# A change to a kernel

A Trainium2 kernel in raw Bass. Each change is traced through the code before it is run; then its result is given, and at the end why.

## The inputs

From the reference program:

~~~python
kernel_name = 'mk_recurrent_d1_jaxref_r8_23be85'
~~~

The reference program's inputs, by name, type and shape:

~~~text
L0_attn_hidden_states: float32 [2, 1024, 512]
L0_attn_w_qkv: float32 [1536, 512]
L0_attn_q_ln_w: float32 [512]
L0_attn_q_ln_b: float32 [512]
L0_attn_k_ln_w: float32 [512]
L0_attn_k_ln_b: float32 [512]
L0_attn_w_out: float32 [512, 512]
L0_ffn_lora_A: float32 [8, 16, 512]
L0_ffn_lora_B: float32 [8, 512, 16]
L0_ffn_W: float32 [512, 512]
L0_ffn_bias: float32 [512]
L0_ffn_lora_weights: float32 [8]
~~~

## The kernel

This version passes the check below. Parts that the changes do not touch are left out, as marked.

~~~python
from contextlib import ExitStack
import concourse.bass as bass
from concourse import mybir
F32 = mybir.dt.float32
F32R = mybir.dt.float32r
BF16 = mybir.dt.bfloat16
ALU = mybir.AluOpType
ACT = mybir.ActivationFunctionType
AX = mybir.AxisListType
P = 128
B, S, D = 2, 1024, 512
H = 32
HD = D // H
DC = D // P
TILES = B * S // P
GT = 4
GROUPS = TILES // GT
SB = S // P
# ... lines 19 to 22 left out
QH = 4
QUADS = B * H // QH
BUFS = 3
# ... lines 26 to 34 left out
CW = 512
MASKED = -1e30
TB = 4
# ... lines 38 to 62 left out
HEAD = 5
TURN_R, NRED = 19, NMAX + 1
FIRST, LAST = QUADS, 0
def slot_at(r):
    i = HEAD + r - (r > TURN_R)
    return 1 + i // NMAX, i % NMAX
# ... lines 69 to 75 stand in the diff
def spread():
    out, done = [], 0
    for unit in SLOTS:
        for n in unit:
            out.append(range(done, done + n))
            done += n
    assert done == NRED
    return out
SPREAD = spread()
def rows_quad(c, end):
    r = slot_of_end(end)
    return slot_at(r)[0] - all(r not in SPREAD[k] for k in range(2 * ROWS_U[c]))
ROWS_U = [2, 9]
ROWS_Q = [rows_quad(c, end) for c, end in enumerate((END0, END1))]
assert ROWS_Q == [1, 1]
assert ROWS_U[0] != ROWS_U[1]
HEAD_ROWS = 0
# ... lines 93 to 98 stand in the diff
    at = 0
    for u in range(NU):
        for c in range(2):
            if ROWS_U[c] == u:
                rows_at[c], owner[at] = at, ("exp", n_exp)
                at, n_exp = at + 1, n_exp + 1
        for j in range(2):
# ... lines 106 to 110 left out
            for r in SPREAD[2 * u + j]:
                red_at[r] = at
                for g in range(2):
                    owner[at] = ("red", 2 * r + g)
                    at += 1
    return exp_at, rows_at, red_at, owner, n_exp
EXP_AT, ROWS_AT, RED_AT, OWNER, FULL_E = places()
PLACES = -(-len(OWNER) // RING) * RING
# ... lines 119 to 121 left out
def has_place(left, at):
    if at not in OWNER:
        return False
    kind, number = OWNER[at]
    if kind == "red":
        return has_slot(left, number // 2)
    if at in ROWS_AT.values():
        return has_rows(left, 0 if ROWS_AT[0] == at else 1)
    return has_unit(left, max(u for (u, j), first in EXP_AT.items() if first <= at))
def count(left, kind, at=PLACES):
    return sum(OWNER[x][0] == kind for x in range(at) if has_place(left, x))
def exp_base(n, left):
    if left == FIRST:
        return HEAD_ROWS
    if left == LAST:
        return HEAD_ROWS + count(FIRST, "exp") + (QUADS - 2) * FULL_E + count(1, "exp") + FULL_E - count(2, "exp")
    return n * FULL_E + HEAD_ROWS + count(FIRST, "exp")
def red_base(n, left):
    if left == FIRST:
        return HEAD
    if left == LAST:
        return HEAD + (QUADS - 1) * NRED + count(1, "red") // 2
    return (n + 1) * NRED + HEAD
# ... lines 145 to 150 left out
assert count(BUFS, "exp") == FULL_E == count(2, "exp") and count(2, "red") == 2 * NRED
assert all(has_place(FIRST, at) for at in range(PLACES - 2 * RING, PLACES) if at in OWNER)
def build(nc, x_in, w_qkv, q_w, q_b, k_w, k_b, w_out, lora_a, lora_b, ffn_w, ffn_bias, lora_w, alibi, out):
    with ExitStack() as ctx:
        sem = lambda name: ctx.enter_context(nc.semaphore(name))
        sb = lambda name, shape, dt: ctx.enter_context(nc.sbuf_tensor(name, shape, dt))
        scratch = {(t, part): nc.dram_tensor(f"{t}{part + 1}_scratch", [B, D, S], F32R, kind="Internal").ap()
                   for t in "qk" for part in range(2)}
        alibi_r = nc.dram_tensor("alibi_scratch", [2, H, N_ALIBI, S], F32R, kind="Internal").ap()
        psum = ctx.enter_context(nc.psum_tensor("psum", [P, 8, 512], F32))
        bank = [psum[:, i, :] for i in range(8)]
        v_all = sb("v_all", [P, QUADS, SB, QH * HD], F32)
        z_all = sb("z_all", [P, TILES, D], F32)
        ident = sb("ident", [P, P], F32)
        mask_q = [sb(f"mask_q{i}", [P, 2 * P], BF16) for i in range(2)]
        mask_k = [sb(f"mask_k{i}", [P, 2, 2 * P], BF16) for i in range(2)]
# ... lines 167 to 170 left out
        turner = Turner(nc, sem, sb, [bank[6], bank[7]], ident, scratch)
        quad_in = QuadLoads(sem, scratch, alibi, alibi_r, ones, low)
        project_stage(nc, sem, bank, turner, quad_in, v_all, z_all, ident, mask_q, mask_k, qT0, kT0, ones,
                      x_in, w_qkv, q_w, q_b, k_w, k_b, lora_a, lora_b, ffn_w, ffn_bias, lora_w)
        attn = v_all
        at = [turner.full[i][:, :, :].rearrange("p a t -> p (a t)") for i in range(2)]
        staged = sem("staged")
        av = attn[:, :, :, :].rearrange("p (b m) k f -> p b m k f", b=B)
        def stage(pool, n, i, t):
            pool.tensor_copy(at[t % 2].rearrange("p (m f) -> p m f", f=QH * HD),
                             av[:, bass.ds((i >> 1) % B, 1), :, bass.ds((i % 2) * TB + t, 1), :]
                             .rearrange("p a m k f -> p (a m k) f")).then_inc(staged, 1)
        qT = [qT0] + [sb(f"qT{i}", [P, 2, S], F32R) for i in range(1, BUFS)]
        kT = [kT0] + [sb(f"kT{i}", [P, 2, S], F32R) for i in range(1, BUFS)]
# ... lines 185 to 192 stand in the diff
    def __init__(self, nc, sem, sb, qk_bank, ident, scratch):
        self.nc, self.qk_bank, self.ident, self.scratch = nc, qk_bank, ident, scratch
        self.qk = [sb(f"qk{i}", [P, 2, 2, D], F32) for i in range(2)]
        self.full = [sb(f"full{i}", [P, 2, 2 * P], F32) for i in range(2)]
        self.part = [[sb(f"part{x + 1}_{i}", [P, 2, 2 * P], F32R) for i in range(2)] for x in range(2)]
        self.ln = sb("ln", [P, 4, DC], F32)
# ... lines 199 to 204 left out
    def tensor(self, pe, n, par, k, pair):
        pe.wait_ge(self.qk_norm, (n >> 2) * 2 + 2)
        pe.wait_ge(self.qk_full, 2 * n - 2 + self.FULL0)
        for x in range(2):
            c = 2 * (k % 2) + x
            for t in range(2):
                mm = pe.transpose(self.qk_bank[par][:, (2 * x + t) * P:(2 * x + t + 1) * P],
                                  self.qk[pair][:, k // 2, t, c * P:(c + 1) * P], self.ident[:, :])
        mm.then_inc(self.qk_turned, 1)
    def scalar(self, act, n, par, k, pair):
# ... lines 215 to 223 left out
        act.activation(self.part[0][par][:, :, :], self.full[par][:, :, :], ACT.Copy).then_inc(self.qk_hi, 1)
    def gpsimd(self, pool, n, par, k, pair):
        pool.wait_ge(self.qk_hi, n + 1)
        pool.tensor_tensor(self.part[1][par][:, :, :], self.full[par][:, :, :], self.part[0][par][:, :, :].bitcast(F32),
                           ALU.subtract).then_inc(self.qk_lo, 1)
# ... lines 229 to 289 left out
def project_stage(nc, sem, bank, turner, quad_in, v_all, z_all, ident, mask_q, mask_k, qT0, kT0, ones,
                  x_in, w_qkv, q_w, q_b, k_w, k_b, lora_a, lora_b, ffn_w, ffn_bias, lora_w):
    WG = 4
    with ExitStack() as ctx:
        sb = lambda name, shape, dt: ctx.enter_context(nc.sbuf_tensor(name, shape, dt))
        wt_hi = sb("wt_hi", [P, DC, WG * D], F32R)
        wt_lo = sb("wt_lo", [P, DC, WG * D], F32R)
        w_raw = [z_all[:, 2 * GT:3 * GT, :], z_all[:, 3 * GT:4 * GT, :]]
        w_raw += [turner.qk[i][:, :, :, :].rearrange("p a b d -> p (a b) d") for i in range(2)]
        xt = sb("xt", [P, GT, D], F32)
        xT_hi = [sb(f"xT_hi{i}", [P, DC, P], F32R) for i in range(2)]
        xT_lo = [sb(f"xT_lo{i}", [P, DC, P], F32R) for i in range(2)]
        ln_rows = sb("ln_rows", [4 * DC, P], F32)
        qk, qk_norm = turner.qk, turner.qk_norm
        bias_bc = sb("bias_bc", [P, D], F32)
        la, lbt = z_all[:, GT, :], z_all[:, GT + 1, :]
        lb = z_all[:, GT + 2, :].rearrange("p (t r) -> p t r", t=DC)
# ... lines 307 to 342 left out
        turn_bank = [bank[0], bank[1]]
        out_bank = bank[2:6]
        prep_bank = [bank[6], bank[7]] + out_bank
        xr = x_in.rearrange("b (t p) d -> (b t) p d", p=P)
        w_src = [w_qkv[g * D:(g + 1) * D, :] for g in range(3)] + [ffn_w]
        UP = turner.UP
        LORA, SMALL = 16 * (1 + DC + 1), 16 * 5
        PREP = len(prep_bank)
        vt = v_all[:, :, :, :].rearrange("p (b m) k f -> p b m k f", b=B)
# ... lines 352 to 361 left out
        with nc.Block() as block:
            @block.sync
            def _(sp):
# ... lines 365 to 371 left out
                for t in range(DC):
# ... lines 373 to 380 left out
                for i, row in enumerate((q_w, q_b, k_w, k_b)):
                    sp.dma_start(ln_rows[i * DC:(i + 1) * DC, :], row.rearrange("(c p) -> c p", p=P)).then_inc(small_in, 16)
                load_x(2)
                load_x(3)
                def body(g, first, last):
                    for t in range(GT):
# ... lines 387 to 389 left out
                        units(g, t, first, lambda *unit: turner.sync(sp, *unit))
                        if last and t == 1:
                            turner.stored(sp, SB)
                            sp.wait_ge(quad_in.alibi_in, 16)
                            quad_in.load_positions(sp, 0, qT0, kT0)
                            quad_in.load(sp, 0, 0, kT0, 1)
                            quad_in.load(sp, 0, 0, qT0, 0)
                            sp.wait_ge(quad_in.ones_set, quad_in.ROWS_SET)
                            quad_in.load_rows(sp, qT0, kT0)
                groups(sp, body)
            @block.gpsimd
            def _(pool):
                pool.memset(eps[:, :], LN_EPS).then_inc(consts, 1)
                for m, fill in ((ident, 0.0), (mask_q[0], 0.0), (mask_q[1], 0.0)):
                    pool.memset(m[:, :], fill).then_inc(consts, 1)
                for m, fill in zip(mask_k, (MASKED, 0.0)):
# ... lines 406 to 410 left out
                put(ident[:, :], 1, 0, 1.0)
                put(mask_q[0][:, :], 2, 0, 1.0)
                put(mask_q[1][:, :], 2, 0, 1.0)
                for g in range(2):
                    put(mask_k[1][:, g, :], 2, P - P * g + 1, MASKED)
                    pool.affine_select(out=mask_k[0][:, g, :], in_=mask_k[0][:, g, :], compare_op=ALU.is_ge, fill=0.0,
                                       base=P * g - P - 2, pattern=[[1, 2 * P]], channel_multiplier=-2).then_inc(consts, 1)
                pool.wait_ge(consts, 13)
                put(mask_q[0][:, :], 2, 1, 1.0)
                quad_in.convert_alibi(pool)
                pool.memset(ones[:, :], 1.0).then_inc(quad_in.ones_set, 1)
                quad_in.low_rows(pool)
                pool.sem_inc(turner.qk_lo, turner.LO0)
                for i in range(2):
                    pool.sem_inc(turner.qk_store[i], turner.STORE0)
                def body(g, first, last):
                    for t in range(GT):
                        units(g, t, first, lambda *unit: turner.gpsimd(pool, *unit))
                groups(pool, body)
            @block.scalar
            def _(act):
                act.sem_inc(turner.qk_full, turner.FULL0)
                def weights_hi(g):
                    for n in range(g * DC, (g + 1) * DC):
                        act.wait_ge(w_turned, n + 1)
                        act.activation(wt_hi[:, n % DC, g * D:(g + 1) * D], prep_bank[n % PREP][:, :], ACT.Copy).then_inc(w_hi_done, 1)
# ... lines 437 to 439 left out
                def x_split(n, par):
                    act.wait_ge(x_turned, n + 1)
                    act.activation(xT_hi[par][:, :, :], turn_bank[par][:, :].rearrange("p (c t) -> p c t", c=DC),
                                   ACT.Copy).then_inc(x_hi, 1)
# ... lines 444 to 452 left out
                def body(g, first, last):
                    for t in range(GT):
# ... lines 455 to 458 left out
                        units(g, t, first, lambda *unit: turner.scalar(act, *unit))
# ... lines 460 to 465 left out
            def _(pe):
                pe.wait_ge(consts, 14)
                def turn_weights(n):
                    g, dc = n // DC, n % DC
# ... lines 470 to 474 left out
                    if g < 3:
                        for t in range(4):
                            mm = pe.transpose(dst[:, t * P:(t + 1) * P], w_raw[g][:, t, dc * P:(dc + 1) * P], ident[:, :])
                    else:
                        pe.wait_ge(lbt_ready, 1)
                        pe.matmul(dst[:, :], la[:, dc * P:(dc + 1) * P], lbt[:, :], start=True, stop=False)
                        for t in range(4):
                            mm = pe.matmul(dst[:, t * P:(t + 1) * P], w_raw[g][:, t, dc * P:(dc + 1) * P], ident[:, :],
                                           start=False, stop=(t == 3))
                    mm.then_inc(w_turned, 1)
                def turn_x(n, t):
                    pe.wait_ge(x_norm, n + 1)
                    for c in range(DC):
                        mm = pe.transpose(turn_bank[t % 2][:, c * P:(c + 1) * P], xt[:, t, c * P:(c + 1) * P], ident[:, :])
                    mm.then_inc(x_turned, 1)
                def project(n, t, which, signal):
                    wcols = slice(which * D, (which + 1) * D)
                    terms = [(xT_hi, wt_hi), (xT_hi, wt_lo), (xT_lo, wt_hi)]
                    for j, (a, w) in enumerate(terms):
                        for c in range(DC):
                            mm = pe.matmul(out_bank[which], a[t % 2][:, c, :], w[:, c, wcols],
                                           start=(j == 0 and c == 0), stop=(j == 2 and c == DC - 1))
                    mm.then_inc(signal, 1)
                for n in range(2 * DC):
                    turn_weights(n)
                pe.wait_ge(lb_scaled, 1)
                for t in range(DC):
                    mm = pe.transpose(turn_bank[1][:, t * P:(t + 1) * P], lb[:, t, :], ident[:, :])
                mm.then_inc(lb_turned, 1)
                for n in range(2 * DC, 3 * DC):
                    turn_weights(n)
                turn_x(0, 0)
                for n in range(3 * DC, WG * DC):
# ... lines 508 to 510 left out
                pe.transpose(turn_bank[1][:, 0:4 * DC], ln_rows[:, :], ident[0:4 * DC, 0:4 * DC]).then_inc(ln_turned, 1)
                pe.wait_ge(w_lo_done, WG * DC)
                def body(g, first, last):
                    for t in range(GT):
# ... lines 515 to 521 left out
                        if todo:
                            turner.tensor(pe, *todo[0])
                        pe.wait_ge(qk_clip, 2 * n + 2)
                        project(n, t, 1, k_out)
                        if todo:
                            turner.tensor(pe, *todo[1])
# ... lines 528 to 535 left out
            def _(v):
                v.sem_inc(qk_clip, 2)
                v.sem_inc(v_done, 1)
                v.sem_inc(z_done, 1)
# ... lines 540 to 545 left out
                def stats(slot, src, base):
                    chain(v.bn_stats(st[:, slot, :], src), base)
                    v.sem_inc(waited, 1)
                    return v.bn_aggr(mv[:, slot, :], st[:, slot, :])
# ... lines 550 to 552 left out
                def x_normalise(n, t, base):
                    v.wait_ge(x_sd, n + 1)
                    chain(v.reciprocal(rs[:, 2:3], sd[:, 2:3]), base)
                    v.tensor_scalar(xt[:, t, :], xt[:, t, :], mv[:, 2, 0:1], rs[:, 2:3], ALU.subtract, ALU.mult).then_inc(x_norm, 1)
                def x_split(n, par):
                    v.wait_ge(x_hi, n + 1)
                    v.tensor_tensor(xT_lo[par][:, :, :], turn_bank[par][:, :].rearrange("p (c t) -> p c t", c=DC),
                                    xT_hi[par][:, :, :].bitcast(F32), ALU.subtract).then_inc(x_lo, 1)
                def weights_lo(g):
                    for n in range(g * DC, (g + 1) * DC):
                        v.wait_ge(w_hi_done, n + 1)
                        v.tensor_tensor(wt_lo[:, n % DC, g * D:(g + 1) * D], prep_bank[n % PREP][:, :],
                                        wt_hi[:, n % DC, g * D:(g + 1) * D].bitcast(F32), ALU.subtract).then_inc(w_lo_done, 1)
# ... lines 566 to 568 left out
                for t in range(DC):
                    lbv = lb[:, t, :].rearrange("p (n r) -> p n r", n=NR)
                    ins = v.tensor_tensor(lbv, lbv, lwb[:, :].unsqueeze(2).broadcast_to([P, NR, LR]), ALU.mult)
# ... lines 572 to 575 left out
                v.tensor_scalar(lbt[:, :], turn_bank[1][:, :], LORA_SCALE, None, ALU.mult).then_inc(lbt_ready, 1)
# ... lines 577 to 580 left out
                for i, scale in enumerate((HD ** -0.5, 1.0)):
                    ins = v.tensor_scalar(turner.ln[:, 2 * i:2 * i + 2, :],
                                          turn_bank[1][:, 2 * i * DC:2 * (i + 1) * DC].rearrange("p (a c) -> p a c", c=DC),
                                          scale, None, ALU.mult)
# ... lines 585 to 587 left out
                def body(g, first, last):
                    for t in range(GT):
# ... lines 590 to 613 left out
                        chain(v.reciprocal(rs[:, 0:2], sd[:, 0:2]), base)
                        for i in range(2):
                            ins = v.tensor_scalar(pair[:, i, t % 2, :], pair[:, i, t % 2, :], mv[:, i, 0:1], rs[:, i:i + 1],
                                                  ALU.subtract, ALU.mult)
                        ins.then_inc(qk_norm, 1)
                        v.wait_ge(z_out, n + 1)
# ... lines 620 to 626 stand in the diff
        prob = [sb(f"prob{i}", [P, QH, CW], F32) for i in range(NPROB)]
        oT = [sb(f"oT{i}", [P, CW], F32) for i in range(2)]
        top = sb("top", [P, 2, 2, SB + 4], F32)
        mcol = [sb(f"mcol{i}", [P, 2, 2, 2, 4], F32R) for i in range(2)]
        mrow = [sb(f"mrow{i}", [32, P], F32) for i in range(2)]
        inv = sb("inv", [P, 2 * 4, QH], F32)
        warm = sb("warm", [P, 1], F32)
        wo_raw = turner.qk[0][:, :, :, :].rearrange("p a b d -> p (a b) d")
        ring, out_t = bank[0:RING], bank[RING]
        loaded, LOADS, LOADED0 = quad_in.loaded, quad_in.SEM, quad_in.POSITIONS
        v_filled = sem("v_filled")
        v_copied = sem("v_copied")
        red_out = [sem(f"red_out{g}") for g in range(2)]
        red_done = sem("red_done")
# ... lines 641 to 653 left out
        wo_hi_done = sem("wo_hi_done")
# ... lines 655 to 657 left out
        HRING = RING - 1
# ... lines 659 to 669 left out
        def exp_number(n, left, at):
            return exp_base(n, left) + count(left, "exp", at)
        with nc.Block() as block:
            @block.sync
            def _(sp):
                def send_rows(s, c):
                    for g in range(2):
                        for p in range(2):
                            r = HALF * g + R_MAX
                            j = 16 * g + 8 * p
                            sp.dma_start(qT[s][r:r + 2, p, c * CW:(c + 1) * CW].bitcast(F32).rearrange("x (b t) -> x b t", t=P),
                                         mrow[c][j:j + 8, :]).then_inc(m_in[c], 16)
                for k in range(2):
                    turner.sync(sp, *turner.last_pair(k))
                quad_in.load_positions(sp, 1, qT[1], kT[1])
                quad_in.load(sp, 1, 1, kT[1], 1)
                quad_in.load(sp, 1, 1, qT[1], 0)
                for k in range(2, turner.UP):
                    turner.sync(sp, *turner.last_pair(k))
# ... lines 689 to 691 left out
                def step(n, s, i, left):
                    new = (s + 2) % BUFS
                    if 2 <= left < FIRST:
                        sp.wait_ge(exp_done, exp_base(n, left) + 1)
                        sp.sem_inc(seen, 1)
                        quad_in.load(sp, n + 2, new, qT[new], 0)
                    for c in sorted(range(2), key=lambda c: ROWS_U[c]):
                        if has_rows(left, c):
                            sp.wait_ge(exp_done, exp_number(n, left, ROWS_AT[c]) + 1)
                            send_rows((s + ROWS_Q[c]) % BUFS, c)
                        if left == FIRST and c == 0:
                            for k in range(1, BUFS):
                                quad_in.load_rows(sp, qT[k], kT[k])
                    if left == FIRST:
# ... lines 706 to 712 stand in the diff
                        sp.sem_inc(seen, 1)
                        quad_in.load(sp, n + BUFS, s, kT[s], 1)
                steps(sp, step)
                sp.wait_ge(m_in[0], ROWS_SEM * QUADS + ROWS0)
                sp.wait_ge(m_in[1], ROWS_SEM * QUADS + ROWS0)
            @block.gpsimd
            def _(pool):
                for c in range(2):
                    pool.sem_inc(m_in[c], ROWS0)
                for k in range(2):
                    turner.gpsimd(pool, *turner.last_pair(k))
                for i in range(BUFS):
                    pool.memset(vq[i][:, :, :, :], 1.0).then_inc(v_filled, 1)
                pool.wait_ge(v_filled, BUFS)
                def copy_v(n, s):
                    pool.tensor_copy(vq[s][:, :, :, 0:HD], v_all[:, bass.ds(n, 1), :, :]
                                     .rearrange("p a k (h d) -> p (a k) h d", h=QH)).then_inc(v_copied, 1)
# ... lines 730 to 735 stand in the diff
                        copy_v(n + 1, (s + 1) % BUFS)
                    for u in range(NU):
                        if has_unit(left, u) and is_diag(u):
                            pool.wait_ge(exp_done, exp_number(n, left, EXP_AT[u, unit_pairs(u) - 1]) + 2)
                            pool.sem_inc(unit_seen, 1)
# ... lines 741 to 748 stand in the diff
                def copy_rows(c, number, src):
                    act.wait_ge(rows_out, number + 1)
                    act.activation(mrow[c][:, :], src[0:32, 0:P], ACT.Copy).then_inc(exp_done, 1)
                for k in range(turner.UP):
                    turner.scalar(act, *turner.last_pair(k))
                act.activation(warm[:, :], ident[:, 0:1], ACT.Exp)
                if HEAD_ROWS:
                    copy_rows(0, 0, ring[2 * HEAD % HRING])
# ... lines 757 to 768 stand in the diff
                            if u == ROWS_U[c] and has_rows(left, c):
                                act.wait_ge(m_in[c], (n + ROWS_Q[c]) * ROWS_SEM + ROWS0)
                                copy_rows(c, 2 * n + 2 + HEAD_ROWS + (ROWS_U[c] > ROWS_U[1 - c]), ring[ROWS_AT[c] % RING])
                        if has_unit(left, u):
# ... lines 773 to 780 stand in the diff
                                    if np == 2:
                                        act.activation(prob[u % NPROB][:, 2 * j + g, 0:w], src[:, 0:w], ACT.Exp).then_inc(exp_done, 1)
# ... lines 783 to 789 stand in the diff
                            take_output(n, left, NU1 - 1, 1)
                steps(act, step)
            @block.tensor
            def _(pe):
                pe.sem_inc(pv_done, PV0)
                def bank_free(n, left, at):
                    back, of = at - RING, left
                    while True:
                        if back < 0:
                            if of == FIRST:
                                break
                            back, of = back + PLACES, of if of == BUFS else of + 1
                        elif has_place(of, back):
                            break
                        else:
                            back -= RING
                    before = n if of == left and back < at else n - 1
                    if of == FIRST and back < 0:
                        uses = [x for x in range(2 * HEAD + HEAD_ROWS) if x % HRING == at % RING]
                        if at % RING < HRING and uses:
                            if uses[-1] == 2 * HEAD:
                                pe.wait_ge(exp_done, 1)
                            else:
                                pe.wait_ge(red_done, uses[-1] + 1)
                        if at % RING == HRING:
                            pe.wait_ge(turner.qk_full, turner.UP * TILES + turner.FULL0)
                        return
                    assert before is n or left == BUFS or of == left + 1
                    kind, _ = OWNER[back]
                    if kind == "exp":
                        pe.wait_ge(exp_done, exp_base(before, of) + count(of, "exp", back) + 1)
                    else:
                        pe.wait_ge(red_done, 2 * red_base(before, of) + count(of, "red", back) + 1)
                def maxima_slot(s, pieces, banks, free):
                    qb, kc = pieces[0][1:]
                    w, n, diag = piece_cols(qb, kc), len(pieces), kc == qb // 4
                    def mask(j, g, dst, cols, start, stop):
                        rows = slice(HALF * g, HALF * (g + 1))
                        src = mask_k[j][rows, g, 2 * P - cols:2 * P]
                        if len(dst.shape) == 3:
                            src = src.unsqueeze(1).broadcast_to([HALF, n, cols])
                        return pe.matmul(dst, mask_q[j][rows, P * g:P * (g + 1)], src, start=start, stop=stop)
                    several = diag and n > 1
                    if several:
                        for j in range(2):
                            for g in range(2):
                                if j == 0:
                                    free(g)
                                mask(j, g, banks[g][:, 0:n * w].rearrange("r (n w) -> r n w", n=n), w, j == 0, False)
                    for x, (p, qb, kc) in enumerate(pieces):
                        for g in range(2):
# ... lines 841 to 843 left out
                            mm = pe.matmul(banks[g][:, x * w:(x + 1) * w], qT[s][rows, p, qb * P:(qb + 1) * P],
                                           kT[s][rows, p, kc * CW:kc * CW + w], start=not several, stop=not diag or several and x == n - 1)
                            if x == n - 1 and (several or not diag):
                                mm.then_inc(red_out[g], 1)
                    if diag and not several:
                        for j in range(2):
                            for g in range(2):
                                mm = mask(j, g, banks[g][:, w - P:w], P, False, j == 1)
                                if j == 1:
                                    mm.then_inc(red_out[g], 1)
                def exponents(n, s, left, u, j):
                    c, kb = UNITS[u]
                    q0, w = unit_cols(u)
                    np, at = unit_pairs(u), EXP_AT[u, j]
                    for k, p in enumerate([j] if np == 2 else range(2)):
                        for g in range(2):
                            if k == 0:
                                bank_free(n, left, at + g)
                            rows = slice(HALF * g, HALF * g + K_EXP)
                            mm = pe.matmul(ring[(at + g) % RING][:, k * w:(k + 1) * w], kT[s][rows, p, kb * P:(kb + 1) * P],
                                           qT[s][rows, p, q0:q0 + w], start=True, stop=True)
                            if p == 1 or np == 2:
                                mm.then_inc(exp_out[g], 1)
                def apply_v(n, s, left, u):
# ... lines 868 to 876 left out
                    for h in range(QH):
                        mm = pe.matmul(out_t[32 * h:32 * h + 32, q0 - CW * c:q0 - CW * c + w], vq[s][:, kb, h, :],
                                       prob[u % NPROB][:, h, 0:w], start=(u == first), stop=(u == final))
                    mm.then_inc(pv_done, 1)
                def turn_rows(c, q, dst):
                    pe.wait_ge(m_cols[c], q + 1)
                    pe.transpose(dst[0:32, 0:P], mcol[c][:, :, :, :, :].bitcast(F32).rearrange("p g a x b -> p (g a x b)"),
                                 ident[:, :]).then_inc(rows_out, 1)
                def turn_output(n, left):
                    for c in range(2):
                        at = RED_AT[TURN_R] + c
                        bank_free(n, left, at)
                        if left == FIRST:
                            pe.transpose(ring[at % RING][:, 0:P], ident[:, :], ident[:, :]).then_inc(red_out[c], 1)
                            continue
                        pe.wait_ge(o_taken, 2 * n + 1 + c)
                        for b in range(4):
                            mm = pe.transpose(ring[at % RING][:, b * P:(b + 1) * P], oT[c][:, b * P:(b + 1) * P], ident[:, :])
                        mm.then_inc(red_out[c], 1)
                def turn_out_weights(n, left, r):
                    pe.wait_ge(wo_in, 16)
                    for x in range(2):
                        at = RED_AT[r] + x
                        bank_free(n, left, at)
                        dc = 2 * r + x
# ... lines 902 to 907 stand in the diff
                        if 2 * r + g >= HRING:
                            pe.wait_ge(red_done, 2 * r + g - HRING + 1)
                    maxima_slot(0, MAX[r], [ring[(2 * r + g) % HRING] for g in range(2)], head_free)
                    if r in turn_after:
                        turner.tensor(pe, *turner.last_pair(turn_after[r]))
                if HEAD_ROWS:
                    pe.wait_ge(red_done, 2 * HEAD - HRING + 1)
                    turn_rows(0, 0, ring[2 * HEAD % HRING])
                def step(n, s, i, left):
                    def slots(which):
                        for r in which:
                            if r == TURN_R:
# ... lines 920 to 925 stand in the diff
                                    pe.wait_ge(loaded[(s + quad) % BUFS], (i + 1 + (s + quad) // BUFS) * LOADS + LOADED0)
                                maxima_slot((s + quad) % BUFS, MAX[k], [ring[(RED_AT[r] + g) % RING] for g in range(2)],
                                            lambda g: bank_free(n, left, RED_AT[r] + g))
                    for u in range(NU):
                        for c in range(2):
                            if u == ROWS_U[c] and has_rows(left, c):
                                bank_free(n, left, ROWS_AT[c])
                                turn_rows(c, n + ROWS_Q[c], ring[ROWS_AT[c] % RING])
# ... lines 934 to 941 left out
                        slots(SPREAD[2 * u])
# ... lines 943 to 950 left out
                        slots(SPREAD[2 * u + 1])
                    if left == FIRST:
                        pe.wait_ge(quad_in.ones_in, quad_in.ROWS_IN * BUFS)
                steps(pe, step)
            @block.vector
            def _(v):
                def maxima(slot, banks, pieces):
                    p, qb, kc = pieces[0]
                    w, n, e = piece_cols(qb, kc), len(pieces), SB * kc + qb - 4 * kc
                    for g in range(2):
                        v.wait_ge(red_out[g], slot + 1)
                        src = banks[g][:, 0:n * w]
                        if n == 1:
                            dst = top[:, g, p, e:e + 1]
                        elif n == 2:
# ... lines 966 to 968 left out
                        v.tensor_reduce(dst, src, AX.X, ALU.max).then_inc(red_done, 1)
                def split(c, chain, slots):
                    v.wait_ge(red_done, 2 * slots)
# ... lines 972 to 977 left out
                    v.tensor_scalar(hi, m, -1.0, None, ALU.mult).then_inc(m_chain, 1)
                    v.wait_ge(m_chain, chain + 1)
                    v.scalar_tensor_tensor(out=lo, in0=m, scalar=-1.0, in1=hi.bitcast(F32), op0=ALU.mult, op1=ALU.subtract)\
                     .then_inc(m_cols[c], 1)
                def normalise(n, slot, banks):
                    for c in range(2):
                        v.wait_ge(red_out[c], slot + 1)
                        o = banks[c].rearrange("p (b h x) -> p b h x", b=4, h=QH)
                        v.reciprocal(inv[:, 4 * c:4 * c + 4, :], o[:, :, :, HD]).then_inc(inv_done, 1)
                        v.wait_ge(inv_done, 2 * n + c + 1)
                        dst = attn[:, bass.ds(n, 1), 4 * c:4 * c + 4, :].rearrange("p a b (h d) -> p (a b) h d", h=QH)
                        v.tensor_tensor(dst, o[:, :, :, 0:HD], inv[:, 4 * c:4 * c + 4, :].unsqueeze(3).broadcast_to([P, 4, QH, HD]),
                                        ALU.mult).then_inc(red_done, 1)
                def reduce(slot, banks, quad, k):
                    maxima(slot, banks, MAX[k])
                    if k == END0:
                        split(0, 3 * quad, slot + 1)
                    if k == END1:
                        split(1, 3 * quad + 1, slot + 1)
                for r in range(HEAD):
                    reduce(r, [ring[(2 * r + g) % HRING] for g in range(2)], 0, r)
                def step(n, s, i, left):
                    for r in range(NRED):
                        if not has_slot(left, r):
                            continue
                        slot = red_base(n, left) + count(left, "red", RED_AT[r]) // 2
                        banks = [ring[(RED_AT[r] + g) % RING] for g in range(2)]
                        if r == TURN_R:
                            if left == FIRST:
                                for c in range(2):
                                    v.wait_ge(red_out[c], slot + 1)
# ... lines 1009 to 1015 stand in the diff
                                v.tensor_tensor(wo_lo[:, dc, :], banks[x], wo_hi[:, dc, :].bitcast(F32), ALU.subtract).then_inc(red_done, 1)
                        else:
# ... lines 1018 to 1028 stand in the diff
        y = [sb(f"y{i}", [P, D], F32) for i in range(2)]
        warm = sb("warm_silu", [P, 1], F32)
# ... lines 1031 to 1038 stand in the diff
        y_done = sem("y_done")
        y_stored = [sem(f"y_stored{i}") for i in range(2)]
        xr = x_in.rearrange("b (t p) d -> (b t) p d", p=P)
        yr = out.rearrange("b (t p) d -> (b t) p d", p=P)
        A0, Y0, MUL0 = 1, 2, 2
        def tiles(eng, step):
            with eng.Fori(0, TILES // TB - 1) as i:
                for t in range(TB):
                    step(i * TB + t, i, t, TB)
            i = TILES // TB - 1
            for t in range(TB):
                step(i * TB + t, i, t, TB - 1 - t)
        with nc.Block() as block:
# ... lines 1052 to 1057 left out
                    sp.dma_start(yr[bass.ds(n, 1)].rearrange("a p d -> (a p) d"), y[t % 2][:, :]).then_inc(y_stored[t % 2], 16)
                    if left >= 2:
                        sp.dma_start(xc[t % 2][:, :], xr[bass.ds(n + 2, 1)].rearrange("a p d -> (a p) d")).then_inc(x_loaded[t % 2], 16)
                tiles(sp, step)
                for t in range(2):
                    sp.wait_ge(y_stored[t], 16 * TILES // 2 + 16)
# ... lines 1064 to 1080 stand in the diff
                                   ACT.Silu).then_inc(gated, 1)
                    if left:
                        cut(n + 1, t + 1)
                act.activation(warm[:, :], ident[:, 0:1], ACT.Silu)
                tiles(act, step)
            @block.tensor
            def _(pe):
                pe.sem_inc(a_turned, A0)
                def turn_tile(n, t):
                    pe.wait_ge(staged, n + 1)
# ... lines 1091 to 1097 stand in the diff
                    pe.wait_ge(a_hi, n + 1)
                    pe.wait_ge(a_lo, n + 1)
                    pe.wait_ge(multiplied, n - 1 + MUL0)
                    for j, (a, w) in enumerate([(aT_hi, wo_hi), (aT_hi, wo_lo), (aT_lo, wo_hi)]):
                        for c in range(DC):
                            mm = pe.matmul(out_bank[t % 2][:, :], a[t % 2][:, c, :], w[:, c, :],
                                           start=(j == 0 and c == 0), stop=(j == 2 and c == DC - 1))
                    mm.then_inc(projected, 1)
                tiles(pe, step)
            @block.vector
            def _(v):
                v.sem_inc(multiplied, MUL0)
                v.sem_inc(y_done, Y0)
                for t in range(2):
# ... lines 1112 to 1120 stand in the diff
                    v.wait_ge(projected, n + 1)
                    v.wait_ge(gated, n + 1)
                    v.tensor_tensor(prod[t % 2][:, :], out_bank[t % 2][:, :], gate[t % 2][:, :], ALU.mult).then_inc(multiplied, 1)
                    v.wait_ge(multiplied, n + 1 + MUL0)
                    v.wait_ge(x_loaded[t % 2], (i * 2 + t // 2) * 16 + 16)
                    v.wait_ge(y_stored[t % 2], (i * 2 + t // 2) * 16 + 16)
# ... lines 1127 to 1137 left out
        left = _np.float32(slopes[h])
# ... lines 1139 to 1164 left out
~~~

## The check

Each version is built for the chip and then run in the instruction-level simulator with its race detector on. The run must end, and the outputs must be finite and agree with the reference within bounds. A version can fail by a data race, a semaphore race, a deadlock, NaN or inf, wrong values, a read of memory that it has not written, or a refusal by the build. The simulator fills memory that was never written with NaN and refuses most reads of bytes that still belong to an earlier tile.

## Change 1, to the kernel above

~~~diff
--- before.py
+++ after.py
@@ -69,7 +69,7 @@
 def slot_of_end(end):
     return next(r for r in range(NRED) if r != TURN_R and slot_at(r)[1] == end)
 def has_slot(left, r):
-    return r == TURN_R or slot_at(r)[0] <= left or left == LAST and r in WO_SLOTS
+    return r == TURN_R or slot_at(r)[0] <= left or left == LAST and r in (*WO_SLOTS, TILE_SLOT)
 def has_unit(left, u):
     return left < FIRST if u < NU1 else left >= 1
 SLOTS = [(1, 1), (0, 1), (1, 1), (0, 1), (1, 1), (0, 2), (1, 1), (0, 2), (0, 1), (2, 0), (2, 0), (1, 0)]
@@ -93,6 +93,7 @@
 U_TAKE1 = NU1 - 1 + LAG
 U_TAKE0 = LAG - 1
 WO_SLOTS = (0, 1)
+TILE_SLOT = 2
 RING = 7
 def places():
     exp_at, rows_at, red_at, owner, n_exp = {}, {}, {}, {}, 0
@@ -185,8 +186,10 @@
         assert (QUADS - 1) % BUFS == 0
         wo_hi = kT[1][:, :, :].rearrange("p a (b d) -> p (a b) d", d=D)
         wo_lo = qT[1][:, :, :].rearrange("p a (b d) -> p (a b) d", d=D)
-        attend_stage(nc, sem, bank, turner, quad_in, qT, kT, v_all, ident, mask_q, mask_k, attn, w_out, wo_hi, wo_lo, stage)
-        combine_stage(nc, sem, bank, x_in, wo_hi, wo_lo, z_all, at, staged, stage, ident, out)
+        aT_hi, aT_lo = ([t[:, i, :].rearrange("p (c x) -> p c x", x=P)[:, 0:DC, :] for i in range(2)] for t in (kT[2], qT[2]))
+        a_hi, a_lo = sem("a_hi"), sem("a_lo")
+        attend_stage(nc, sem, bank, turner, quad_in, qT, kT, v_all, ident, mask_q, mask_k, attn, w_out, wo_hi, wo_lo, stage, staged, at, aT_hi, aT_lo, a_hi, a_lo)
+        combine_stage(nc, sem, bank, x_in, wo_hi, wo_lo, z_all, at, staged, stage, aT_hi, aT_lo, a_hi, a_lo, ident, out)
 class Turner:
     UP = 4
     FULL0, LO0, STORE0 = 4, 2, 32
@@ -620,7 +623,7 @@
                         v.tensor_tensor(z_all[:, bass.ds(n, 1), :].rearrange("p a d -> p (a d)"), out_bank[3], bias_bc[:, :],
                                         ALU.add).then_inc(z_done, 1)
                 groups(v, body)
-def attend_stage(nc, sem, bank, turner, quad_in, qT, kT, v_all, ident, mask_q, mask_k, attn, w_out, wo_hi, wo_lo, stage):
+def attend_stage(nc, sem, bank, turner, quad_in, qT, kT, v_all, ident, mask_q, mask_k, attn, w_out, wo_hi, wo_lo, stage, staged, at, aT_hi, aT_lo, a_hi, a_lo):
     with ExitStack() as ctx:
         sb = lambda name, shape, dt: ctx.enter_context(nc.sbuf_tensor(name, shape, dt))
         vq = [sb(f"vq{i}", [P, SB, QH, 32], F32) for i in range(BUFS)]
@@ -706,7 +709,7 @@
                         quad_in.load_positions(sp, 2, qT[2], kT[2])
                         turner.stored(sp, TILES)
                         quad_in.load(sp, 2, 2, kT[2], 1)
-                    if left == 1:
+                    if left == 2:
                         sp.dma_start(wo_raw[:, :, :], w_out.rearrange("(t p) d -> p t d", p=P)).then_inc(wo_in, 16)
                     if BUFS <= left < FIRST:
                         sp.wait_ge(exp_done, exp_number(n, left, EXP_AT[NU1 - 1, unit_pairs(NU1 - 1) - 1]) + 2)
@@ -730,6 +733,9 @@
                 for k in range(2, turner.UP):
                     turner.gpsimd(pool, *turner.last_pair(k))
                 def step(n, s, i, left):
+                    if left == LAST:
+                        pool.wait_ge(red_done, 2 * red_base(n, left))
+                        stage(pool, 0, 0, 0)
                     if left >= 1:
                         if left < FIRST:
                             pool.wait_ge(pv_done, unit_number(n - 2, 0, NU1) + PV0)
@@ -741,8 +747,7 @@
                             pool.affine_select(out=prob[u % NPROB][:, :, 0:P], in_=prob[u % NPROB][:, :, 0:P], compare_op=ALU.is_ge,
                                                fill=0.0, base=0, pattern=[[0, QH], [1, P]], channel_multiplier=-1).then_inc(masked, 1)
                     if left == LAST:
-                        pool.wait_ge(red_done, 2 * red_base(n, left) + count(left, "red"))
-                        stage(pool, 0, 0, 0)
+                        stage(pool, 1, 0, 1)
                 steps(pool, step)
             @block.scalar
             def _(act):
@@ -757,12 +762,6 @@
                 def take_output(n, left, u, c):
                     act.wait_ge(pv_done, unit_number(n, left, u) + 1 + PV0)
                     act.activation(oT[c][:, :], out_t[:, :], ACT.Copy).then_inc(o_taken, 1)
-                def take_weights(n, left, slots):
-                    for r in slots:
-                        for x in range(2):
-                            if left == LAST and r in WO_SLOTS:
-                                act.wait_ge(red_out[x], red_base(n, left) + r + 1)
-                                act.activation(wo_hi[:, 2 * r + x, :], ring[(RED_AT[r] + x) % RING], ACT.Copy).then_inc(wo_hi_done, 1)
                 def step(n, s, i, left):
                     for u in range(NU):
                         for c in range(2):
@@ -773,8 +772,6 @@
                             w, np = unit_cols(u)[1], unit_pairs(u)
                             act.wait_ge(pv_done, unit_number(n, left, u) - NPROB + 1 + PV0)
                             for j in range(np):
-                                if j == 1:
-                                    take_weights(n, left, SPREAD[2 * u])
                                 for g in range(2):
                                     src = ring[(EXP_AT[u, j] + g) % RING]
                                     act.wait_ge(exp_out[g], unit_base(n, left) + pairs_before(left, u) + j + 1)
@@ -783,7 +780,10 @@
                                     else:
                                         act.activation(prob[u % NPROB][:, g:QH:2, 0:w], src[:, 0:2 * w].rearrange("r (p w) -> r p w", p=2),
                                                        ACT.Exp).then_inc(exp_done, 1)
-                            take_weights(n, left, SPREAD[2 * u + 1] if np == 2 else [*SPREAD[2 * u], *SPREAD[2 * u + 1]])
+                        if left == LAST and TILE_SLOT in (*SPREAD[2 * u], *SPREAD[2 * u + 1]):
+                            act.wait_ge(red_out[0], red_base(n, left) + TILE_SLOT + 1)
+                            act.activation(aT_hi[0], ring[RED_AT[TILE_SLOT] % RING].rearrange("p (c t) -> p c t", c=DC), ACT.Copy)\
+                               .then_inc(a_hi, 1)
                         if u == U_TAKE0 and left < FIRST:
                             take_output(n, left, -1, 0)
                         if u == U_TAKE1 and left < FIRST:
@@ -902,6 +902,14 @@
                         for t in range(4):
                             mm = pe.transpose(ring[at % RING][:, t * P:(t + 1) * P], wo_raw[:, t, dc * P:(dc + 1) * P], ident[:, :])
                         mm.then_inc(red_out[x], 1)
+                def turn_first_tile(n, left, r):
+                    pe.wait_ge(staged, 1)
+                    for x in range(2):
+                        bank_free(n, left, RED_AT[r] + x)
+                    for c in range(DC):
+                        mm = pe.transpose(ring[RED_AT[r] % RING][:, c * P:(c + 1) * P], at[0][:, c * P:(c + 1) * P], ident[:, :])
+                        if c >= DC - 2:
+                            mm.then_inc(red_out[DC - 1 - c], 1)
                 pe.wait_ge(loaded[0], LOADS + LOADED0)
                 for r in range(HEAD):
                     def head_free(g):
@@ -920,6 +928,8 @@
                                 turn_output(n, left)
                             elif left == LAST and r in WO_SLOTS:
                                 turn_out_weights(n, left, r)
+                            elif left == LAST and r == TILE_SLOT:
+                                turn_first_tile(n, left, r)
                             elif has_slot(left, r):
                                 quad, k = slot_at(r)
                                 if k == 0:
@@ -1009,7 +1019,17 @@
                                     v.memset(inv[:, 4 * c:4 * c + 4, :], 0.0).then_inc(red_done, 1)
                             else:
                                 normalise(n, slot, banks)
+                        elif r == TILE_SLOT and left == LAST:
+                            v.wait_ge(a_hi, 1)
+                            v.tensor_tensor(aT_lo[0], ring[RED_AT[r] % RING].rearrange("p (c t) -> p c t", c=DC),
+                                            aT_hi[0].bitcast(F32), ALU.subtract).then_inc(a_lo, 1)
+                            v.wait_ge(a_lo, 1)
+                            v.sem_inc(red_done, 1)
+                            v.sem_inc(red_done, 1)
                         elif left == LAST:
+                            for x in range(2):
+                                v.wait_ge(red_out[x], slot + 1)
+                                v.tensor_scalar(wo_hi[:, 2 * r + x, :], banks[x], 1.0, None, ALU.mult).then_inc(wo_hi_done, 1)
                             for x in range(2):
                                 dc = 2 * r + x
                                 v.wait_ge(wo_hi_done, dc + 1)
@@ -1018,11 +1038,9 @@
                             quad, k = slot_at(r)
                             reduce(slot, banks, n + quad, k)
                 steps(v, step)
-def combine_stage(nc, sem, bank, x_in, wo_hi, wo_lo, z_all, at, staged, stage, ident, out):
+def combine_stage(nc, sem, bank, x_in, wo_hi, wo_lo, z_all, at, staged, stage, aT_hi, aT_lo, a_hi, a_lo, ident, out):
     with ExitStack() as ctx:
         sb = lambda name, shape, dt: ctx.enter_context(nc.sbuf_tensor(name, shape, dt))
-        aT_hi = [sb(f"aT_hi{i}", [P, DC, P], F32R) for i in range(2)]
-        aT_lo = [sb(f"aT_lo{i}", [P, DC, P], F32R) for i in range(2)]
         xc = [sb(f"xc{i}", [P, D], F32) for i in range(2)]
         gate = [sb(f"gate{i}", [P, D], F32) for i in range(2)]
         prod = [sb(f"prod{i}", [P, D], F32) for i in range(2)]
@@ -1031,8 +1049,6 @@
         turn_bank, out_bank = [bank[0], bank[1]], [bank[2], bank[3]]
         x_loaded = [sem(f"xc_loaded{i}") for i in range(2)]
         a_turned = sem("a_turned")
-        a_hi = sem("a_hi")
-        a_lo = sem("a_lo")
         projected = sem("projected")
         gated = sem("gated")
         multiplied = sem("multiplied")
@@ -1064,17 +1080,16 @@
             @block.gpsimd
             def _(pool):
                 def step(n, i, t, left):
-                    if left:
+                    if left >= 2:
                         pool.wait_ge(a_turned, n + A0)
-                        stage(pool, n + 1, i + (t + 1) // TB, (t + 1) % TB)
+                        stage(pool, n + 2, i + (t + 2) // TB, (t + 2) % TB)
                 tiles(pool, step)
             @block.scalar
             def _(act):
                 def cut(n, t):
-                    act.wait_ge(a_turned, n + 1 + A0)
-                    act.activation(aT_hi[t % 2][:, :, :], turn_bank[t % 2][:, :].rearrange("p (c t) -> p c t", c=DC),
+                    act.wait_ge(a_turned, n + A0)
+                    act.activation(aT_hi[t % 2], turn_bank[t % 2][:, :].rearrange("p (c t) -> p c t", c=DC),
                                    ACT.Copy).then_inc(a_hi, 1)
-                cut(0, 0)
                 def step(n, i, t, left):
                     act.wait_ge(y_done, n - 1 + Y0)
                     act.activation(gate[t % 2][:, :], z_all[:, bass.ds(n, 1), :].rearrange("p a d -> p (a d)"),
@@ -1091,7 +1106,6 @@
                     for c in range(DC):
                         mm = pe.transpose(turn_bank[t % 2][:, c * P:(c + 1) * P], at[t % 2][:, c * P:(c + 1) * P], ident[:, :])
                     mm.then_inc(a_turned, 1)
-                turn_tile(0, 0)
                 def step(n, i, t, left):
                     if left:
                         turn_tile(n + 1, t + 1)
@@ -1112,9 +1126,8 @@
                     v.sem_inc(y_stored[t], 16)
                 def cut(n, t):
                     v.wait_ge(a_hi, n + 1)
-                    v.tensor_tensor(aT_lo[t % 2][:, :, :], turn_bank[t % 2][:, :].rearrange("p (c t) -> p c t", c=DC),
-                                    aT_hi[t % 2][:, :, :].bitcast(F32), ALU.subtract).then_inc(a_lo, 1)
-                cut(0, 0)
+                    v.tensor_tensor(aT_lo[t % 2], turn_bank[t % 2][:, :].rearrange("p (c t) -> p c t", c=DC),
+                                    aT_hi[t % 2].bitcast(F32), ALU.subtract).then_inc(a_lo, 1)
                 def step(n, i, t, left):
                     if left:
                         cut(n + 1, t + 1)
~~~

### Trace

1. Hunks in order.
- `has_slot`: slot 2 now exists at `left == LAST`. `TILE_SLOT = 2` is added.
- `build`: `aT_hi`/`aT_lo` become views of `kT[2]`/`qT[2]`; `a_hi`, `a_lo` are created there; both stage signatures grow.
- SP: the `wo_raw` load moves from `left == 1` to `left == 2`.
- Pool: `stage(0)` moves to the start of the last step with a lower `red_done` wait, and `stage(1)` stands at its end.
- ACT: `take_weights` is removed; a copy of tile 0 into `aT_hi[0]` is added.
- PE: `turn_first_tile` is added and dispatched.
- Vector: it writes `wo_hi`, and gains a tile 0 branch with two `sem_inc(red_done, 1)`.
- Combine: `turn_tile(0, 0)` and both `cut(0, 0)` go; pool stages n+2; ACT waits `n + A0`.

2. Numbers. QUADS = 16. `red_base` gives n = -1 at FIRST and n = 15 at LAST; `load(sp, n + 2, new, ...)` with `new = (s + 2) % BUFS` gives s = n % 3. NRED is the SLOTS sum, 20. SPREAD[0] = {0}, SPREAD[1] = {1}, SPREAD[2] is empty, SPREAD[3] = {2}; slot 19 sits in unit 11. At LAST the slots are 0, 1, 2, 19, and `count(...)//2` gives offsets 0, 1, 2, 3.

3. Are `kT[2]`/`qT[2]` still live? Slot 2 last holds quad 14, whose units below NU1 run at n = 14. Loads at left 2 and 3 fetch quad 15 into slot 0, and rows sent at n = 14 go to `(s + 1) % 3` = 0. At n = 15 exponents use s = 0. ACT writes `aT_hi[0]` only after `red_out[0]` from a later PE transpose, and matmuls complete in program order. Vector's `aT_lo[0]` write follows `a_hi`. Shape: `t[:, i, :]` is [128, 1024], then [128, 8, 128], cut to [128, 4, 128]; index 1 takes the other half, so the two tiles are disjoint. Dtype stays F32R.

4. Does `stage(0)` read finished attention? It selects batch `(0 >> 1) % 2` = 0, the eight quads 0 to 7, k = 0. The pool waits for `2 * red_base(n, LAST)`: HEAD, 15 full steps and the left 1 slots, at two increments each, so every normalise through quad 14 is done. `stage(1)` reads quads 0 to 7, k = 1. Vector's concurrent normalise writes quad 15, different bytes. The destinations `full[0]`/`full[1]` were last read for the last pairs, by pool's own `qk_hi`-ordered subtract.

5. Can PE's `wait_ge(staged, 1)` close a cycle? It stands in unit 1 of n = 15. Pool needs its n = 14 work and vector's n = 14 reductions. Those need PE instructions already issued at n = 14, and ACT exponents whose PE matmuls were issued too. The `pv_done` credit depends on NPROB and LAG, whose lines are not printed, but the added wait follows unit 1's matmuls and asks only for n = 14 results. The stage also precedes the n = 15 masks, which ask for ACT's n = 15 work. No edge returns to the blocked PE.

6. PE red counts. Weight slots increment each `red_out` once. The tile increments `red_out[1]` at c = 2 and `red_out[0]` at c = 3. ACT waits `red_base + 3` on `red_out[0]`, met by the last transpose, so all four blocks are in. Slot 19 waits `red_base + 4` on both, the fourth increment. These agree.

7. Ring reuse. If unit 0 has two pairs and unit 1 has one, the places are exp 0-1, red 2-3, exp 4-5, red 6-7, exp 8-9, tile 10-11. Bank 10 % 7 = 3 waits on red place 3, `2 * red_base + 2`, which is weight slot 0's second low part; place 11 waits on exp place 4. Users of banks 3 and 4 afterwards see owner "red", now with `has_place` true, and wait for +5 and +6. Vector gives those only after `wait_ge(a_lo, 1)`, hence after its read has completed; `sem_inc` alone would be no completion signal, but this wait supplies one. ACT's read of the bank precedes through `a_hi`, so ACT and vector do not collide there. The second place is reserved without a write, which harms nothing.

8. Could PE wait for +5 while ACT has not reached the tile copy? ACT copies after unit 1's exponentials; unit 1's matmuls and the tile transposes are both issued before any place after 11. ACT therefore arrives.

9. Vector weights. `take_weights` carried `red_out[x]` waits and the `wo_hi_done` increments; vector now has `v.wait_ge(red_out[x], slot + 1)` and increments 1, 2, then 3, 4, met by `dc + 1`. PSUM to SBUF with F32R output by `tensor_scalar` is a form `split` already has (`hi`), and one PSUM input per instruction is legal. `kT[1]` last served quad 13, ordered by PE's red increments.

10. `wo_raw` at left 2: `qk[0]` is last read by transposes in the project stage. SP at left 2 first waits `exp_done` for that step, long after. PE still waits `wo_in` 16. The new `at` parameter: printed inner functions use their own local `at`, and `turn_first_tile` assigns none, so it reaches the tile list. Lines 641 to 669 are only partly printed; no rebinding is visible.

11. Combine, n = 0. `staged` is 2. PE turns tile 1 on `staged >= 2`; `a_turned` goes from A0 = 1 to 2. ACT's `cut(1)` waits 1 + 1 = 2. Vector's `cut(1)` waits `a_hi >= 2`. PE projects tile 0 on `a_hi`, `a_lo` >= 1, both set in the attend stage. Pool waits `a_turned >= 1` and writes `at[0]`: was tile 0 read? ACT's attend copy proves it was, and the blocks are separated as all the recycled SBUF and PSUM requires; the Block's own code is not printed.

12. Middle, n = 5: pool waits 6, meaning tile 5 turned, then stages tile 7 over `at[1]`. PE turns tile 6 into bank 0 after project 4 waited `a_hi`, `a_lo` >= 5, so tile 4 is cut. ACT's `cut(6)` overwrites `aT_hi[0]` after tile 6 is turned, which follows project 4 on PE. For staging batch 1, n + 2 = 8 selects i = 2 and quads 8 to 15; the dropped final `red_done` wait is replaced by this a_turned chain, since vector cuts in combine only after its attend work.

13. Last: tail left = 3, 2 stages tiles 14 and 15 with (t + 2) = 2, 3 and i = 3, k = 6, 7. Left 1, 0 stage nothing; PE turns 15 at n = 14 on `staged >= 16`, exactly the total.

14. Remaining: lines 145 to 150 are unprinted and could involve the LAST count. SBUF falls by four 2 KiB tiles in combine, and attend gains none.

15. Weighing: no fault is found. The riskiest new access is the `aT_hi[0]` write over `kT[2]`, closed by ACT's `red_out[0]` wait on a later PE transpose; next is the tile's ring bank, closed by `v.wait_ge(a_lo, 1)` ahead of the increments. The version is expected to pass.

Verdict before the run: it passes the check (chance of passing: 90 in 100).

### Result

The version passed the check. It also gave the right result on a Trainium2 chip.

## Why change 1 passed

A near version failed with a semaphore race:

~~~text
SemaphoreRace: PE (I-7009) increments semaphore 155:red_out1 from 322 to 323 and is not ordered after DVE (I-8007)'s wait for it >= 322, which can be met by PE (I-6990) (incremented it to 322) and also by this update: on hardware the wait may pass after either.
~~~

From that version to this one:

~~~diff
--- before.py
+++ after.py
@@ -909,6 +909,6 @@
                     for c in range(DC):
                         mm = pe.transpose(ring[RED_AT[r] % RING][:, c * P:(c + 1) * P], at[0][:, c * P:(c + 1) * P], ident[:, :])
-                    mm.then_inc(red_out[0], 1)
-                    pe.sem_inc(red_out[1], 1)
+                        if c >= DC - 2:
+                            mm.then_inc(red_out[DC - 1 - c], 1)
                 pe.wait_ge(loaded[0], LOADS + LOADED0)
                 for r in range(HEAD):
~~~

The fragile place is `red_out[1]` for the tile slot, where PE fills only one bank but both semaphores must rise. With 20 slots per full step and 15 at `left == 1`, `red_base` at LAST is 5 + 300 + 15 = 320. Weight slots 0 and 1 bring `red_out[1]` to 321 and 322, the tile to 323. Vector's `v.wait_ge(red_out[x], slot + 1)` for slot 1 is the wait for 322.

The near version raised 323 with `pe.sem_inc(red_out[1], 1)`. Such an increment is the sequencer's and does not wait for earlier transposes to complete. It could arrive while the slot 1 transpose (I-6990) is unfinished, so the value 322 could come from I-7009, and vector would read `banks[1]` too early. The message names exactly this.

Here `mm.then_inc(red_out[DC - 1 - c], 1)` attaches the increments to real transposes: c = 2 raises `red_out[1]`, c = 3 raises `red_out[0]`. The rule is the Trainium skill's: in the PSUM page an engine-attached increment fires on completion while one on a sequencer instruction does not, and the tensor engine page has matmuls complete in program order. ACT waits on `red_out[0]`, the last transpose, so the whole tile is present. Vector's own `v.sem_inc(red_done, 1)` pair follows `v.wait_ge(a_lo, 1)`, after its read of the bank has completed.

The trace in hindsight. The forecast was right. Step 6 carried most weight: the increments at c = 2 and c = 3 and the waits for `red_base + 3` and `red_base + 4` recount correctly. It tested values and whether the four blocks were in, but not whether 323's increment could precede 322's; only step 3's remark on matmul order bears on that. Step 7 did apply the completion rule to vector's `sem_inc`. Step 9 is false in a detail: it says that `split` already has the PSUM to SBUF form with its `hi`, but `split(c, chain, slots)` is given no bank, and the maxima are reduced into `top`, an SBUF tensor, so it is a precedent only for the F32R output of `tensor_scalar`. A VectorE read of PSUM that writes F32R in SBUF is printed in `x_split`, as a `tensor_tensor`, so the forecast does not suffer. Step 7's place numbers assume two pairs in unit 0 and one in unit 1, step 5 leaves NPROB and LAG open, step 11 leans on Block code, and step 14 on unprinted lines. The pass settles that the build accepts the asserts and that this run neither deadlocks nor races.

To carry over. When a slot produces nothing for one of its paired semaphores, check whether the filler increment on PE rides on a matmul or transpose or is a bare `sem_inc`, which can overtake the earlier transpose's increment and satisfy its wait.
